# A change to a kernel

A Trainium2 kernel in raw Bass. Each change is traced through the code before it is run; then its result is given, and at the end why.

## The inputs

The reference program's inputs, by name, type and shape:

~~~text
L0_attn_x: float32 [8, 1024, 128]
L0_attn_W_in: float32 [512, 128]
L0_attn_conv_w: float32 [256, 4]
L0_attn_conv_b: float32 [256]
L0_attn_W_x: float32 [96, 256]
L0_attn_W_dt: float32 [256, 64]
L0_attn_b_dt: float32 [256]
L0_attn_A_log: float32 [256, 16]
L0_attn_Dp: float32 [256]
L0_attn_W_out: float32 [128, 256]
L0_ffn_Wqkv: float32 [384, 128]
L0_ffn_bqkv: float32 [384]
L0_ffn_Wo: float32 [128, 128]
L0_ffn_bo: float32 [128]
L0_ffn_g1: float32 [128]
L0_ffn_be1: float32 [128]
L0_ffn_g2: float32 [128]
L0_ffn_be2: float32 [128]
L0_ffn_Wg: float32 [8, 128]
L0_ffn_W1: float32 [8, 128, 512]
L0_ffn_b1: float32 [8, 512]
L0_ffn_W2: float32 [8, 512, 128]
L0_ffn_b2: float32 [8, 128]
~~~

## The kernel

This version passes the check below. Parts that the changes do not touch are left out, as marked.

~~~python
from contextlib import ExitStack
import concourse.bass as bass
from concourse import mybir
ALU = mybir.AluOpType
ACT = mybir.ActivationFunctionType
AX = mybir.AxisListType
F32 = mybir.dt.float32
BF16 = mybir.dt.bfloat16
I32 = mybir.dt.int32
P = 128
SEQS, LENGTH, D = 8, 1024, 128
DI, NST, RANK, TAPS = 256, 16, 64, 4
HEADS, HD, EXPERTS, DF = 4, 32, 8, 512
# ... lines 14 to 17 left out
CH = DI // P
# ... lines 19 to 21 left out
GROUPS, GT = 16, 4
# ... lines 23 to 25 left out
CAP = SEQS * LENGTH + P
ROW = 2 * D + 1
# ... lines 28 to 33 left out
def mamba(nc, sem, carrier, banks, pairs, sel, ident, half_neg, x, w_in_t, conv_rows, per_channel, w_x_t, w_dt_t, w_out_t, x1, c_rows, late_loads, s_late,
# ... lines 35 to 38 left out
    with ctx:
# ... lines 40 to 65 left out
        sp = front["xT"].rearrange("p (c l) -> p c l", c=CH)
# ... lines 67 to 79 left out
        at = 2 * 4 * ROW
# ... lines 81 to 165 left out
        def ring_of(g, n):
            return (parity(g) * len(DIAGONAL) + DIAGONAL.index(n)) % 2
        def two_before(g, n):
            i = DIAGONAL.index(n) - 2
# ... lines 170 to 181 left out
        def _(sp_):
            def load(dst, src, done):
                sp_.dma_start(dst, src).then_inc(done, 16)
# ... lines 185 to 237 left out
            def step(g):
                for n in range(NST):
# ... lines 240 to 244 left out
                    if n == 3 and not past(g, 1):
                        for dst, src in late_loads:
                            sp_.dma_start(dst, src).then_inc(s_late, 16)
# ... lines 248 to 280 left out
        def _(pe):
# ... lines 282 to 300 left out
            def z_turned(g):
# ... lines 302 to 306 left out
                for half in range(2):
                    if past(g, 1) and has(g + 1):
                        pe.wait_ge(s_xc, 2 * (g + 1) + 1 + half)
                    for j in (2 * half, 2 * half + 1):
                        l = TAPS - 1 + j * P
                        mm = pe.matmul((m1, m0)[half][:, j % 2 * DI:(j % 2 + 1) * DI], xnT[:, parity(g), l:l + P],
# ... lines 313 to 323 left out
            def turn_b(f):
# ... lines 325 to 327 left out
                elif past(f, 1):
# ... lines 329 to 346 left out
            def state_in(g, n):
# ... lines 348 to 361 left out
                if n in DIAGONAL:
                    pe.wait_ge(s_diag, g * len(DIAGONAL) + DIAGONAL.index(n) + 1)
                else:
                    pe.wait_ge(s_ub, g * (NST // 2) + n // 2 + 1)
                for c in range(CH):
                    if past(k, 2):
                        pe.wait_ge(s_scan, 2 * (k - 2) + c + 1)
                    for j in range(TT):
                        dst = ps_bx[n % 2 * CH + c][:, j * P:(j + 1) * P]
                        if n in DIAGONAL:
                            mm = pe.matmul(dst, uT[parity(g)][:, j, c * P:(c + 1) * P], bdiag[:, ring_of(g, n), j, :],
                                           start=True, stop=True)
                        else:
                            mm = pe.transpose(dst, ub[:, n // 2 % 2, j, c * P:(c + 1) * P], ident[:, :])
# ... lines 376 to 401 left out
            def t_project(t):
# ... lines 403 to 405 left out
                elif has(t + 1):
# ... lines 407 to 455 left out
            def step(g):
                for n in range(NST):
# ... lines 458 to 461 left out
                    elif has(g + 1):
# ... lines 463 to 528 left out
        def _(act):
            def root(out, var, s_out, count):
                act.activation(out[:, :], var, ACT.Ln, bias=eps[:, 0:1]).then_inc(s_out, 1)
                act.wait_ge(s_out, 2 * count + 1)
                act.activation(out[:, :], out[:, :], ACT.Exp, scale=-0.5).then_inc(s_out, 1)
            def f_root(f):
# ... lines 535 to 537 left out
                root(rstd, mv[:, :, 1], s_frstd, f)
            def t_root(t):
# ... lines 540 to 542 left out
                root(trstd, tsq[:, :], s_trstd, t)
            def f_norm(f):
# ... lines 545 to 547 left out
                for t in range(TT):
                    i = act.activation(xn[:, t, :], xin[:, t, :], ACT.Copy, scale=rstd[:, t:t + 1])
# ... lines 550 to 570 left out
            def skip(g):
# ... lines 572 to 574 left out
                for c in range(CH):
                    i = act.activation(xd[:, c, :], xc[parity(g)][:, c, :], ACT.Copy, scale=dpw[:, c:c + 1])
                i.then_inc(s_xd, 1)
            def z_gate(g):
                if past(g, 2):
                    act.wait_ge(s_gate, g - 1)
                for half in range(2):
                    act.wait_ge(s_z_mm, 2 * g + 1 + half)
                    act.activation(zsT[:, parity(g), 2 * half:2 * half + 2, :],
                                   (m1, m0)[half][:, :].rearrange("p (j d) -> p j d", j=2), ACT.Silu).then_inc(s_z, 1)
# ... lines 585 to 612 left out
            def decay(g, n):
# ... lines 614 to 618 left out
                for c in range(CH):
                    e = act.activation(abuf[:, n % RING, c, :], delta[parity(g)][:, c, :], ACT.Exp,
                                       scale=aneg[:, c, n:n + 1])
                e.then_inc(s_a, 1)
            def scaled(g, n):
# ... lines 624 to 628 left out
                for j in range(TT):
                    i = act.activation(ub[:, n // 2 % 2, j, :], uT[parity(g)][:, j, :], ACT.Copy,
                                       scale=bT[:, parity(g), j, n:n + 1])
# ... lines 632 to 637 left out
            def t_squares(t):
# ... lines 639 to 641 left out
                for j in range(TT):
                    i = act.activation(yg[:, 0, j * P:(j + 1) * P], m0[:, j * P:(j + 1) * P], ACT.Square, scale=D ** -0.5, accum_out=tsq[:, j:j + 1])
                i.then_inc(s_tstat, 1)
            def norm_ahead(j):
# ... lines 646 to 649 left out
                for i in range(TT):
                    c = (j * TT + i) * D
                    a = act.activation(front["xn"][:, c:c + D], front["xg"][:, c:c + D], ACT.Identity,
                                       bias=front["shift"][:, i:i + 1], scale=front["rstd"][:, i:i + 1])
# ... lines 654 to 689 left out
            def step(g):
                for n in range(NST):
# ... lines 692 to 697 left out
                    elif has(g + 1):
# ... lines 699 to 708 left out
                    if n % 2 == 1 and n < NST - 1:
                        scaled(g, n + 2)
                    elif n % 2 == 1 and has(g + 1):
                        scaled(g + 1, 1)
# ... lines 713 to 742 left out
            act.activation(aneg[:, :, :], aneg[:, :, :], ACT.Copy, scale=-1.0).then_inc(s_aneg, 1)
# ... lines 744 to 747 left out
            scaled(0, 1)
# ... lines 749 to 755 left out
        def _(dve):
# ... lines 757 to 781 left out
            def scan(g, n):
# ... lines 783 to 788 left out
                for c in (range(CH), reversed(range(CH)))[(n + 2) % NST in PRODUCT]:
                    if n in PRODUCT:
                        dve.wait_ge(s_bu, g * len(PRODUCT) + PRODUCT.index(n) + 1)
                    else:
                        dve.wait_ge(s_bx, made(g, n) + c + 1)
                    dve.tensor_tensor_scan(hbuf[:, n % RING, c, :], abuf[:, n % RING, c, :], ps_bx[n % 2 * CH + c][:, :],
                                           hstate[:, bass.ds(g * (NST * CH) + n * CH + c, 1)],
                                           ALU.mult, ALU.add).then_inc(s_scan, 1)
            def input_product(g, n):
                if n == 0:
                    dve.wait_ge(s_u, g + 1)
                dve.wait_ge(s_brep, g * len(PRODUCT) + PRODUCT.index(n) + 1)
# ... lines 801 to 811 left out
            def t_add(t):
# ... lines 813 to 816 left out
                for j in range(TT):
                    i = dve.scalar_tensor_tensor(out=x1t[:, j, :], in0=m0[:, j * P:(j + 1) * P], scalar=trstd[:, j:j + 1],
                                                 in1=xres[:, j, :], op0=ALU.mult, op1=ALU.add)
                i.then_inc(s_x1, 1)
            def stats_ahead(j):
# ... lines 822 to 827 left out
                dve.tensor_scalar(front["vare"][:, :], front["mv"][:, :, 1], EPS, None, ALU.add)
# ... lines 829 to 835 left out
            def fold_w1(e):
                dve.wait_ge(S["weights_summed"], e + 1)
                dve.scalar_tensor_tensor(out=w["w1"][:, e, :], in0=w["w1"][:, e, :], scalar=w["norm1"][:, 0:1],
                                         in1=ps_bx[e % 4][:, :], op0=ALU.mult, op1=ALU.add).then_inc(S["w1_folded"], 1)
            def v_ahead():
# ... lines 841 to 843 left out
                dve.tensor_tensor(front["vs"].rearrange("p (a i d) -> p a i d", a=2, i=TT)[:, 0],
                                  m1[:, :].rearrange("p (w d) -> p w d", w=TT),
                                  w["rows"][:, 0, :].unsqueeze(1).broadcast_to([P, TT, D]), ALU.add)\
# ... lines 847 to 856 left out
            def step(g):
                for n in range(NST):
# ... lines 859 to 862 left out
                    elif past(g, 1):
# ... lines 864 to 876 left out
            def split_biases():
                bres = ygT[0:EXPERTS, :, :].rearrange("p t d -> p (t d)")[:, 0:DF]
                bmid = x1t[0:EXPERTS, :, :].rearrange("p t d -> p (t d)")[:, 0:DF // 2].bitcast(BF16)
                first, parts = biases[:, 0:DF], bias_parts[:, 0:DF]
                dve.memset(bias_parts[:, :], 0.0)
                dve.tensor_scalar(first, first, 1.0 / D, None, ALU.mult).then_inc(bias_chain, 1)
                dve.wait_ge(bias_chain, 1)
                dve.tensor_copy(parts[0:EXPERTS, :], first).then_inc(bias_chain, 1)
                dve.wait_ge(bias_chain, 2)
                dve.tensor_tensor(bres, first, parts[0:EXPERTS, :], ALU.subtract).then_inc(bias_chain, 1)
# ... lines 887 to 906 left out
            dve.tensor_reduce(w_mean[:, :], w_out[:, :, :], AX.X, ALU.add).then_inc(s_wout, 1)
# ... lines 908 to 926 left out
        def _(pool):
# ... lines 928 to 933 left out
            def diagonal(g, n):
# ... lines 935 to 937 left out
                if past(g, 1) or DIAGONAL.index(n) >= 2:
# ... lines 939 to 987 left out
            def step(g):
                for n in range(NST):
# ... lines 990 to 997 left out
                    elif past(g, 1):
# ... lines 999 to 1001 left out
                    elif n == 0 and past(g, 1):
# ... lines 1003 to 1025 left out
QUADS = 18
TILES = 4 * QUADS
# ... lines 1028 to 1032 left out
def attention(nc, sem, carrier, banks, pairs, sel, ident, half_neg, w, shared, x1, v_rows, routed, expert_loads, sb, arena, front, S):
    ps_s, ps_p, ps_to, ps_ot = banks[0:4]
    a1 = banks[4]
    a0, a2 = banks[6:8]
# ... lines 1037 to 1041 left out
    before = sb("before", [P, P], BF16)
# ... lines 1043 to 1088 left out
    desti = sb("desti", [P, DEEP, GT], I32)
# ... lines 1090 to 1098 left out
    first = sb("first", [P, 1])
# ... lines 1100 to 1103 left out
    after = sb("place_after_done", [P, 1])
# ... lines 1105 to 1107 left out
    padi = sb("padi", [1, EXPERTS], I32)
    padf = sb("padf", [1, EXPERTS])
    x1_g = group_rows(x1)
    def due(s, q):
        j = (s - q) // 4
        return [j] if (s - q) % 4 == 0 and 0 <= j < GROUPS else []
# ... lines 1114 to 1117 left out
    def later(s, q, made):
        return [j for j in due(s, q) if j >= made]
    def sync(sp):
        def load_x(j):
# ... lines 1122 to 1127 left out
            if j == GROUPS // 2:
# ... lines 1129 to 1131 left out
        def load_pk(j):
# ... lines 1133 to 1135 left out
            if j == GROUPS // 2:
# ... lines 1137 to 1161 left out
        def load_pads(q):
# ... lines 1163 to 1167 left out
            _, end = nc.values_load_multi_w_load_instructions(
                padi[0:1, 4 * q:4 * q + 4], engines=[mybir.EngineType.SP], min_val=0, max_val=EXPERTS * CAP - P,
                skip_runtime_bounds_check_because="an expert's count is at most the number of rows")
            for e in range(4):
                sp.dma_start(routed[bass.ds(end[e], P), :], padrow[:, :]).then_inc(S["pad_scattered"], 16)
        def slot(s):
# ... lines 1174 to 1184 left out
            for j in due(s, 12):
# ... lines 1186 to 1190 left out
        return slot
    def tensor(pe):
# ... lines 1193 to 1214 left out
        def scores(j):
# ... lines 1216 to 1219 left out
            if j >= 3:
                pe.wait_ge(S["lsum_ready"], j - 2)
# ... lines 1222 to 1229 left out
        def turn_probs(j):
            pe.wait_ge(S["probs_ready"], j + 1)
            if j >= 1:
                pe.wait_ge(S["o_ready"], j)
# ... lines 1234 to 1244 left out
        def turn_o(j):
            pe.wait_ge(S["o_ready"], j + 1)
            if j >= 1:
                pe.wait_ge(S["oT_copied"], j)
# ... lines 1249 to 1251 left out
        def project_o(j):
            pe.wait_ge(S["oT_copied"], j + 1)
            if j == 0:
                pe.wait_ge(S["w1_folded"], EXPERTS)
            pe.wait_ge(S["max_subtracted"], min(j + 3, GROUPS))
            if j >= 1:
                pe.wait_ge(S["lsum_ready"], j)
# ... lines 1259 to 1297 left out
        def early_table(part):
# ... lines 1299 to 1301 left out
            elif part == 1:
# ... lines 1303 to 1312 left out
        def late_table(part):
            if part == 0:
                pe.wait_ge(S["carried"], 3 * GROUPS)
                pe.matmul(a2[:, 0:EXPERTS], ones[:, :], cum_h[:, :], start=True, stop=True).then_inc(S["table_summed"], 1)
            elif part == 1:
# ... lines 1318 to 1325 left out
        def slot(s):
            if s in (-5, -4):
                fold_gate(s + 5)
            for j in due(s, 0):
                scores(j)
            for j in due(s, 5):
                sum_values(j)
            for j in due(s, 10):
                project_o(j)
            for j in due(s, 3):
# ... lines 1336 to 1338 left out
            for j in due(s, 7):
# ... lines 1340 to 1344 left out
            for j in due(s, 17):
# ... lines 1346 to 1354 left out
        return slot
    def scalar(act):
        def b_norm(j):
# ... lines 1358 to 1361 left out
            for i in range(POOL_TILES, GT):
                a = act.activation(xn[:, j % 2, i, :], xg[:, j % 2, i, :], ACT.Identity,
                                   bias=shift[:, i:i + 1], scale=rstd[:, i:i + 1])
            a.then_inc(S["b_normed"], 1)
        def root(out, var, s_out, before):
            act.activation(out[:, :], var, ACT.Ln, bias=eps1[:, 0:1]).then_inc(s_out, 1)
            act.wait_ge(s_out, before + 1)
            act.activation(out[:, :], out[:, :], ACT.Exp, scale=-0.5).then_inc(s_out, 1)
        def b_root(j):
# ... lines 1371 to 1375 left out
            root(rstd, mv[:, :, 1], S["b_rstd"], roots(j))
        def r1_root(j):
# ... lines 1378 to 1381 left out
            root(rstd1, mv1[:, :, 1], S["r1_rstd"], 3 * j)
        def norm1(j):
# ... lines 1384 to 1386 left out
            for i in range(GT):
                a = act.activation(pk[:, j % DEEP, i, 0:D], r1[:, j % 2, i, :], ACT.Identity, bias=shift1[:, i:i + 1],
                                   scale=rstd1[:, i:i + 1])
# ... lines 1390 to 1406 left out
        def exponent(j):
            act.wait_ge(S["max_subtracted"], j + 1)
            if j >= 2:
                act.wait_ge(S["probs_transposed"], j - 1)
                act.wait_ge(S["summed"], j - 1)
            act.activation(pr[:, j % 2, :, :], sub[:, :, :].rearrange("p (i h) k -> p i (h k)", h=HEADS), ACT.Exp, scale=SCALE)\
# ... lines 1413 to 1419 left out
        def copy_oT(j):
# ... lines 1421 to 1423 left out
            act.activation(oT[:, :, :], ps_ot[:, :].rearrange("p (i q) -> p i q", i=GT), ACT.Copy)\
               .then_inc(S["oT_copied"], 1)
        def slot(s):
            for j in due(s, 4):
                copy_pT(j)
            for j in due(s, 2):
# ... lines 1430 to 1432 left out
            for j in due(s, 8):
# ... lines 1434 to 1441 left out
            for j in due(s, 12):
                r1_root(j)
            for j in due(s, 15):
                norm1(j)
        return slot
    def vector(dve):
# ... lines 1448 to 1456 left out
        def less_mean(out, mean, root, s_out, before, s_used, j):
            dve.wait_ge(s_out, before + 2)
            dve.wait_ge(s_used, j)
            dve.scalar_tensor_tensor(out=out[:, :], in0=mean, scalar=-1.0, in1=root[:, :],
                                     op0=ALU.mult, op1=ALU.mult).then_inc(s_out, 1)
        def b_shift(j):
            if j >= 3:
                dve.wait_ge(S["xn_by_pool"], j - 2)
            less_mean(shift, mv[:, :, 0], rstd, S["b_rstd"], roots(j), S["b_normed"], j)
        def r1_shift(j):
            less_mean(shift1, mv1[:, :, 0], rstd1, S["r1_rstd"], 3 * j, S["r1_normed"], j)
# ... lines 1468 to 1471 left out
        def copy_v(j):
# ... lines 1473 to 1475 left out
            for h in range(2):
                i = dve.tensor_tensor(vs[:, j % 2, 2 * h:2 * h + 2, :], wide(v_pair)[:, h, :, 0:D],
                                      w["rows"][:, 0, :].unsqueeze(1).broadcast_to([P, 2, D]), ALU.add)
            i.then_inc(S["v_copied"], 1)
        def logits_of_x(j):
# ... lines 1481 to 1483 left out
            if j >= DEEP:
                dve.wait_ge(S["lsum_ready"], j - DEEP + 1)
            for h in range(2):
                i = dve.tensor_tensor(lx[:, j % DEEP, 2 * h:2 * h + 2, :], wide(v_pair)[:, h, :, D:],
                                      consts_l[:, 0:1, :].broadcast_to([P, 2, EXPERTS]), ALU.add)
# ... lines 1489 to 1498 left out
        def norm_o(j):
            dve.wait_ge(S["probs_ready"], j + 1)
            dve.tensor_reduce(tot[:, :], pr[:, j % 2, :, :].rearrange("p i (h k) -> p (i h) k", k=BLK), AX.X, ALU.add)\
               .then_inc(S["summed"], 1)
            dve.wait_ge(S["summed"], j + 1)
# ... lines 1504 to 1508 left out
            dve.tensor_tensor(o[:, :, :].rearrange("p i (h e) -> p (i h) e", e=HD),
                              ps_to[:, :].rearrange("p (h e) -> p h e", e=HD),
                              rs[:, :].unsqueeze(2).broadcast_to([P, GT * HEADS, HD]), ALU.mult)\
               .then_inc(S["o_ready"], 1)
        def residual(j):
# ... lines 1514 to 1517 left out
            for h in range(2):
                i = dve.tensor_tensor(r1[:, j % 2, 2 * h:2 * h + 2, :], wide(o_pair)[:, h, :, 0:D],
                                      xb[:, j % DEEP, 2 * h:2 * h + 2, :], ALU.add)
            i.then_inc(S["r1_ready"], 1)
        def logits_of_o(j):
# ... lines 1523 to 1525 left out
            for h in range(2):
                i = dve.tensor_tensor(lsum[:, j % 2, 2 * h:2 * h + 2, :], wide(o_pair)[:, h, :, D:],
                                      lx[:, j % DEEP, 2 * h:2 * h + 2, :], ALU.add)
            i.then_inc(S["lsum_ready"], 1)
# ... lines 1530 to 1550 left out
        def place(j):
            dve.wait_ge(S["ranks_counted"], j + 1)
            dve.tensor_tensor(pose[:, :, :], a2[:, 0:GT * EXPERTS].rearrange("p (w e) -> p w e", w=GT),
                              shared["region"][:, :].unsqueeze(1).broadcast_to([P, GT, EXPERTS]), ALU.add)\
               .then_inc(S["row_ids"], 1)
            dve.tensor_reduce(picked[:, :], hot_h[:, :, :].rearrange("p w e -> p e w"), AX.X, ALU.add)\
               .then_inc(S["carried"], 1)
            dve.wait_ge(S["row_ids"], 5 * j + 1)
            dve.tensor_tensor(pose[:, :, :], pose[:, :, :], hot_h[:, :, :], ALU.mult).then_inc(S["row_ids"], 1)
            dve.wait_ge(S["carried"], 3 * j + 1)
            dve.tensor_tensor(cum[:, :], cum[:, :], picked[:, :], ALU.add).then_inc(S["carried"], 1)
            dve.wait_ge(S["row_ids"], 5 * j + 2)
            dve.tensor_reduce(dest[:, :], pose[:, :, :], AX.X, ALU.add).then_inc(S["row_ids"], 1)
            dve.wait_ge(S["carried"], 3 * j + 2)
            dve.tensor_copy(cum_h[:, :], cum[:, :]).then_inc(S["carried"], 1)
            dve.wait_ge(S["row_ids"], 5 * j + 3)
            if j >= DEEP:
                dve.wait_ge(S[f"rows_scattered{j % DEEP}"], 16 * GT * (j // DEEP))
            dve.tensor_copy(desti[:, j % DEEP, :], dest[:, :]).then_inc(S["row_ids"], 1)
            dve.tensor_copy(pk[:, j % DEEP, :, 2 * D].bitcast(I32), shared["ids"][:, j * GT:(j + 1) * GT])\
               .then_inc(S["row_ids"], 1)
            dve.wait_ge(S["row_ids"], 5 * j + 5)
            dve.sem_inc(S["dest_ready"], 1)
        def fold_gate_columns():
            scale = w["norm1"][:, 0:1]
            dve.tensor_scalar(gate[:, :], w["wg"][:, :], scale, None, ALU.mult)
# ... lines 1577 to 1589 left out
        def split_second_biases():
            chain, parts, second = S["gap_chain"], w["bias_parts"][:, DF:], w["biases"][:, DF:]
            dve.tensor_tensor(second, second, w["rows"][0:EXPERTS, 3, :], ALU.add).then_inc(chain, 1)
# ... lines 1593 to 1607 left out
        at, at128, full128 = (shared["place"][:, i:i + 1] for i in range(3))
        def early_table(part):
# ... lines 1610 to 1613 left out
            elif part == 1:
# ... lines 1615 to 1617 left out
                dve.tensor_tensor_scan(tend[:, :], onesr[:, :], early[:, :], 0.0, ALU.mult, ALU.add).then_inc(chain, 1)
                dve.wait_ge(chain, 3)
                dve.tensor_scalar(full[:, :], tend[:, :], at, None, ALU.is_le)
                dve.tensor_tensor(over[:, :], early[:, :], tend[:, :], ALU.subtract)
                dve.scalar_tensor_tensor(out=part_[:, :], in0=tend[:, :], scalar=at, in1=early[:, :], op0=ALU.is_le,
                                         op1=ALU.mult).then_inc(chain, 1)
                dve.wait_ge(chain, 4)
                dve.tensor_reduce(te[:, :], full[:, :], AX.X, ALU.add)
                dve.tensor_scalar(over[:, :], over[:, :], float(EARLY_TILES), 0.0, ALU.add, ALU.max)
                dve.tensor_reduce(tfirst[:, :], part_[:, :], AX.X, ALU.add).then_inc(chain, 1)
            elif part == 2:
                dve.wait_ge(chain, 5)
                dve.tensor_tensor(trow[:, :], at, tfirst[:, :], ALU.subtract)
                dve.tensor_scalar(first[:, :], te[:, :], float(CAP), None, ALU.mult)
# ... lines 1632 to 1634 left out
                dve.tensor_tensor(after[:, :], at, done[:, 0:1], ALU.add).then_inc(chain, 1)
                dve.tensor_scalar(trow[:, :], trow[:, :], float(P), None, ALU.mult).then_inc(chain, 1)
                dve.wait_ge(chain, 8)
                dve.tensor_tensor(cols[:, 1:2], trow[:, :], first[:, :], ALU.add).then_inc(chain, 1)
# ... lines 1639 to 1643 left out
        def late_table(part):
            chain = S["table_chain"]
            tiles = ps_s[:, 0:EXPERTS]
            if part == 0:
                dve.wait_ge(S["table_summed"], 4)
                dve.tensor_scalar(more[:, :], a2[:, 0:EXPERTS], at128, None, ALU.is_gt).then_inc(chain, 1)
                dve.tensor_tensor(padf[:, :], a2[0:1, 0:EXPERTS], shared["region"][0:1, :], ALU.add).then_inc(chain, 1)
                dve.wait_ge(chain, 2)
                dve.tensor_copy(padi[:, :], padf[:, :]).then_inc(chain, 1)
            elif part == 1:
# ... lines 1654 to 1657 left out
                dve.tensor_tensor_scan(tend[:, :], onesr[:, :], rest[:, :], 0.0, ALU.mult, ALU.add).then_inc(chain, 1)
                dve.wait_ge(chain, 5)
                dve.tensor_scalar(full[:, :], tend[:, :], at, None, ALU.is_le)
                dve.scalar_tensor_tensor(out=part_[:, :], in0=tend[:, :], scalar=at, in1=weight[:, :], op0=ALU.is_le,
                                         op1=ALU.mult).then_inc(chain, 1)
                dve.wait_ge(chain, 6)
                dve.tensor_reduce(te[:, :], full[:, :], AX.X, ALU.add)
                dve.tensor_reduce(tfirst[:, :], part_[:, :], AX.X, ALU.add).then_inc(chain, 1)
            elif part == 2:
# ... lines 1667 to 1669 left out
                dve.tensor_scalar(first[:, :], te[:, :], float(CAP), None, ALU.mult)
                dve.tensor_scalar(cols[:, 0:1], te[:, :], float(EXPERTS - 1), None, ALU.min).then_inc(chain, 1)
                dve.wait_ge(chain, 8)
                dve.scalar_tensor_tensor(out=cols[:, 1:2], in0=trow[:, :], scalar=live[:, 0:1], in1=first[:, :],
                                         op0=ALU.mult, op1=ALU.add).then_inc(chain, 1)
# ... lines 1675 to 1679 left out
        def slot(s):
            if s == -9:
                fold_gate_columns()
            for j in due(s, 6):
                norm_o(j)
            for j in due(s, 1):
# ... lines 1686 to 1689 left out
            for j in due(s, 11):
# ... lines 1691 to 1693 left out
            for j in due(s, 13):
# ... lines 1695 to 1697 left out
            for j in due(s, 16):
                choose(j)
            for j in due(s, 18):
                place(j)
# ... lines 1702 to 1717 left out
        return slot
    def gpsimd(pool):
# ... lines 1720 to 1725 left out
        pool.tensor_copy(padrow[:, 2 * D:].bitcast(I32), shared["ids"][:, GT * GROUPS:]).then_inc(S["masks_made"], 1)
        def row(i):
            return w["rows"][:, i, :].unsqueeze(1).broadcast_to([P, GT, D])
        def norm_part(j):
# ... lines 1730 to 1733 left out
            for i in range(POOL_TILES):
                a = pool.tensor_scalar(xn[:, j % 2, i, :], xg[:, j % 2, i, :], rstd[:, i:i + 1], shift[:, i:i + 1],
                                       ALU.mult, ALU.add)
            a.then_inc(S["xn_by_pool"], 1)
        def with_bias(j):
# ... lines 1739 to 1743 left out
            pool.tensor_tensor(xb[:, j % DEEP, :, :], xn[:, j % 2, :, :], row(1), ALU.add)\
                .then_inc(S["xb_ready"], 1)
        def scale_logits(j):
            pool.wait_ge(S["lsum_ready"], j + 1)
# ... lines 1748 to 1753 left out
            pool.tensor_tensor(lg[:, j % 2, :, :], lg[:, j % 2, :, :],
                               consts_l[:, 1:2, :].broadcast_to([P, GT, EXPERTS]), ALU.add).then_inc(S["lg_ready"], 1)
        def scatter(j):
            pool.wait_ge(S["dest_ready"], j + 1)
            pool.wait_ge(S[f"pk_x1_loaded{j % DEEP}"], 16 * GT * (j // DEEP + 1))
            pool.wait_ge(S["r1_normed"], j + 1)
            pool.sem_inc(carrier, 1)
            for i in range(GT):
                pool.indirect_dma_start(
                    out=routed[:, :], out_offset=bass.IndirectOffsetOnAxis(ap=desti[:, j % DEEP, i:i + 1], axis=0),
                    in_=pk[:, j % DEEP, i, :], in_offset=None).then_inc(S[f"rows_scattered{j % DEEP}"], 16)
        def slot(s):
            for j in later(s, -6, 2):
                norm_part(j)
            for j in due(s, 14):
                scale_logits(j)
            for j in due(s, -3):
                with_bias(j)
            for j in due(s, 21):
                scatter(j)
        return slot
    return S, (sync, tensor, scalar, vector, gpsimd)
def experts(nc, sem, banks, sel, ident, half_neg, w, shared, carrier, routed, out, sb, arena, R):
    RINGS = 8
# ... lines 1778 to 1781 left out
    ps_yt, ps_h, ps_f = banks[6], banks[4:6], (banks[2], banks[3], banks[1])
    rows = arena[:, :].rearrange("p (r i d) -> p r i d", r=RINGS, i=4)
# ... lines 1784 to 1786 left out
    scaled = sb("rows_scaled", [P, 4, D])
    summed = sb("rows_and_expert", [P, 2, 4, D])
    zn = sb("zn", [P, 2, 4, D])
    zg = sb("zg", [P, 4, D])
    z = sb("z", [P, 2, 4, D])
    z_out = sb("z_out", [P, 2, 4, D])
    res = sb("res", [P, 2, 4, D])
    tokens = sb("tokens", [P, 2, 4], I32)
    stat_a = sb("d_stat_a", [P, 4, 6])
    mv_a = sb("d_mv_a", [P, 4, 2])
    stat_b = sb("d_stat_b", [P, 4, 6])
    mv_b = sb("d_mv_b", [P, 4, 2])
    eps = sb("d_eps", [P, 1])
    rstd = [sb(f"d_rstd_{c}", [P, 4]) for c in "ab"]
    shift = [sb(f"d_shift_{c}", [P, 4]) for c in "ab"]
    names = """w1_loaded0 w1_loaded1 w1_loaded2 w1_loaded3 y_transposed yT_copied hidden_summed
        hidden_ready expert_summed eps_set stats_a stats_b roots_a roots_b zn_ready zg_ready z_ready z_out_ready
        res_ready out_scattered0 out_scattered1"""
    S = {n: sem("D_" + n) for n in names.split()}
# ... lines 1806 to 1814 stand in the diff
        _, four = nc.values_load_multi_w_load_instructions(
            shared["tiles"][0:1, table, 4 * q:4 * q + 4], engines=[engine], min_val=0, max_val=top,
            skip_runtime_bounds_check_because="the table is clamped to this range where it is made")
        return four
    def sync(sp):
        def load_rows(q):
            if q == 0:
                sp.wait_ge(R["early_chain"], EARLY_STEPS)
                for i in range(4):
                    sp.wait_ge(R[f"rows_scattered{i}"], 16 * 4 * len(range(i, EARLY_GROUPS, 4)))
                    sp.sem_inc(carrier, 1)
            if 4 * q == EARLY_TILES:
                sp.wait_ge(R["table_chain"], TABLE_STEPS)
                sp.wait_ge(R["pad_scattered"], 16 * (EXPERTS + 1))
                sp.sem_inc(carrier, 1)
                for i in range(4):
                    sp.wait_ge(R[f"rows_scattered{i}"], 16 * 4 * GROUPS // 4)
                    sp.sem_inc(carrier, 1)
            first = quad_of(1, q, mybir.EngineType.SP, EXPERTS * CAP)
            if q < 4:
                sp.wait_ge(R["scores"], GROUPS - 1 + q // 2)
                sp.sem_inc(carrier, 1)
            elif q < RINGS:
                sp.wait_ge(R["values_summed"], GROUPS - 3 + q // 2)
                sp.sem_inc(carrier, 1)
            else:
                sp.wait_ge(S["res_ready"], 2 * (q - RINGS + 1))
                sp.sem_inc(carrier, 1)
            for i in range(tiles_of(q)):
                sp.dma_start(rows[:, q % RINGS, i, :], routed[bass.ds(first[i], P), :])\
                  .then_inc(S[f"w1_loaded{i}"] if q == 0 else s_rows[q % 4], 16)
        def load_w1(t):
            q, i = divmod(t, 4)
            if t == 0:
                sp.wait_ge(R["w1_folded"], EXPERTS)
                sp.sem_inc(carrier, 1)
                sp.wait_ge(R["early_chain"], EARLY_STEPS)
# ... lines 1852 to 1854 left out
                sp.wait_ge(S["hidden_summed"], t - W1_RING + 1)
                sp.sem_inc(carrier, 1)
            sp.dma_start(w1[:, t % W1_RING, :], w["w1"][:, bass.ds(e[t], 1), :].rearrange("p o f -> p (o f)"))\
              .then_inc(S[f"w1_loaded{t % W1_RING}"], 16)
        e = []
        def slot(s):
            if s == -4:
                load_w1(0)
                load_rows(0)
                for t in range(1, W1_RING):
                    load_w1(t)
            for t in tile(s, -2):
                if t >= W1_RING:
                    load_w1(t)
                if t % 4 == (3 if t == EARLY_TILES - 1 else 1) and t // 4 + 1 < QUADS and t != EARLY_TILES - 3:
# ... lines 1870 to 1876 stand in the diff
        def turn_y(t):
            q, i = divmod(t, 4)
            if q == 0:
                pe.wait_ge(S[f"w1_loaded{i}"], 32)
            elif i == 0:
                pe.wait_ge(s_rows[q % 4], 16 * sum(tiles_of(r) for r in range(q % 4 or 4, q + 1, 4)))
            if t == 0:
                pe.wait_ge(R["q_copied"], GROUPS)
            else:
                pe.wait_ge(S["yT_copied"], t)
            pe.transpose(ps_yt[:, 0:P], rows[:, q % RINGS, i, 0:D], ident[:, :])\
              .then_inc(S["y_transposed"], 1)
        def hidden(t):
            if t == 0:
                pe.wait_ge(R["lx_ready"], GROUPS)
            if t >= 2:
                pe.wait_ge(S["hidden_ready"], t - 1)
            pe.wait_ge(S[f"w1_loaded{t % W1_RING}"], 16 * (t // W1_RING + 2))
            pe.wait_ge(S["yT_copied"], t + 1)
            for k in range(DF // P):
                mm = pe.matmul(ps_h[t % 2][:, k * P:(k + 1) * P],
                               w1[:, t % W1_RING, k * P:(k + 1) * P],
                               yT[:, t % YT_RING, :], start=True, stop=True)
            mm.then_inc(S["hidden_summed"], 1)
        def outward(t):
            q, i = divmod(t, 4)
            if t == 0:
                pe.wait_ge(R["early_chain"], EARLY_STEPS)
                pe.wait_ge(R["experts_loaded"], 16)
                pe.wait_ge(R["gap_chain"], 12)
            if t == EARLY_TILES:
# ... lines 1908 to 1918 stand in the diff
            for k in range(DF // P):
                mm = pe.matmul(dst, hT[:, t % 2, k, :],
                               w["w2"][:, bass.ds(e[t], 1), k, :].rearrange("p o d -> p (o d)"),
                               start=False, stop=k == DF // P - 1)
            mm.then_inc(S["expert_summed"], 1)
        def slot(s):
            for t in tile(s, 0):
                turn_y(t)
            for t in tile(s, 1):
                hidden(t)
            for t in tile(s, 2):
                outward(t)
        return slot
    def scalar(act):
        def copy_yT(t):
            act.wait_ge(S["y_transposed"], t + 1)
            if t >= YT_RING:
                act.wait_ge(S["expert_summed"], t - YT_RING + 1)
            act.activation(yT[:, t % YT_RING, :], ps_yt[:, 0:P], ACT.Identity, bias=1.0)\
               .then_inc(S["yT_copied"], 1)
        def relu(t):
            act.wait_ge(S["hidden_summed"], t + 1)
            if t >= 2:
                act.wait_ge(S["expert_summed"], t - 1)
            act.activation(hT[:, t % 2, :, :], ps_h[t % 2][:, :].rearrange("p (k t) -> p k t", t=P), ACT.Relu)\
               .then_inc(S["hidden_ready"], 1)
        def root(n, s_stats, s_out, s_used, q):
            act.wait_ge(s_stats, (4, 2)[n] * (q + 1))
            if q >= 1:
                act.wait_ge(s_used, q)
            if q == 0:
                act.wait_ge(S["eps_set"], 1)
            act.activation(rstd[n][:, :], (mv_a, mv_b)[n][:, :, 1], ACT.Ln, bias=eps[:, 0:1]).then_inc(s_out, 1)
            act.wait_ge(s_out, ROOT_STEPS * q + 1)
            act.activation(rstd[n][:, :], rstd[n][:, :], ACT.Exp, scale=-0.5).then_inc(s_out, 1)
        def norm_a(q, half):
            if half == 0:
# ... lines 1956 to 2001 stand in the diff
            dve.wait_ge(s_out, ROOT_STEPS * q + 2)
            if q >= 1:
# ... lines 2004 to 2027 stand in the diff
            stats(lambda i: summed[:, q % 2, i, :], stat_a, mv_a, S["stats_a"], 4 * q + 2, S["roots_a"], q)
# ... lines 2029 to 2035 stand in the diff
            dve.tensor_tensor(zg[:, 0:n, :], zn[:, q % 2, 0:n, :], row(4, n), ALU.mult).then_inc(S["zg_ready"], 1)
            dve.wait_ge(S["zg_ready"], q + 1)
            if q >= 2:
                dve.wait_ge(S["z_out_ready"], q - 1)
            dve.tensor_tensor(z[:, q % 2, 0:n, :], zg[:, 0:n, :], row(5, n), ALU.add).then_inc(S["z_ready"], 1)
# ... lines 2041 to 2085 stand in the diff
          consts, ids, out):
    x1 = nc.dram_tensor("x1_rows", [SEQS * LENGTH, D], F32, kind="Internal").ap()
    c_rows = nc.dram_tensor("c_rows", [2, NST, HALF], F32, kind="Internal").ap()
    v_rows = nc.dram_tensor("v_rows", [2, GT * P, D], F32, kind="Internal").ap()
    routed = nc.dram_tensor("routed", [EXPERTS * CAP + P, ROW], F32, kind="Internal").ap()
    with ExitStack() as ctx:
        def sb(name, shape, dt=F32):
            return ctx.enter_context(nc.sbuf_tensor(name, shape, dt))
        def sem(name):
            return ctx.enter_context(nc.semaphore(name))
        pairs = [ctx.enter_context(nc.psum_tensor(f"bank_pair{i}", [P, 2, 512], F32)) for i in range(4)]
        banks = [pairs[i // 2][:, i % 2, :] for i in range(8)]
        sel = sb("sel", [96, EXPERTS, P], BF16)
        ident = sb("ident", [P, P])
        half_neg = sb("half_neg", [P, 4])
        w = {"wqk": sb("w_qkv", [P, 3 * D + EXPERTS]), "bqk": sb("b_qk", [P, 2]), "wo": sb("w_o", [P, D + EXPERTS]),
             "wo_rows": sb("w_o_rows", [P, D]),
             "wg": sb("w_g", [P, EXPERTS]), "rows": sb("row_params", [P, 6, D]),
# ... lines 2104 to 2106 left out
        idt = sb("idt", [P, ids.shape[1]], I32)
        at, shared = 0, {"ids": idt, "tiles": sb("tiles_of_experts", [1, 2, TILES], I32)}
        for name, n in TABLE:
            shared[name] = table[:, at:at + n]
            at += n
        late = [(w["wqk"][:, 0:3 * D], wqkv_t), (w["bqk"][:, :], bqk), (w["wo"][:, 0:D], wo_t), (w["wo_rows"][:, :], wo_rows), (w["wg"][:, :], wg_t),
                (w["rows"][:, :, :].rearrange("p i d -> p (i d)"), rows.partition_broadcast(P)),
# ... lines 2114 to 2121 left out
        front.update(x1t=sb("x1t", [P, GT, D]), stat=sb("b_stat", [P, GT, 6]), mv=sb("b_mv", [P, GT, 2]), mask_l=sb("mask_l", [POS, P], BF16),
                     mask_r=sb("mask_r", [POS, GT * HEADS, BLK], BF16))
# ... lines 2124 to 2126 left out
        names = """masks_cleared masks_made cleared kz_cleared x1_stored xg_loaded0 xg_loaded1 b_stats b_variance b_rstd b_normed xn_by_pool
            b_transposed xT_copied q_projected k_projected q_copied k_copied v_projected v_copied v_stored vbd_loaded0 vbd_loaded1
            xb_ready gap_chain weights_summed w1_folded scores max_found max_subtracted probs_ready probs_transposed pT_copied values_summed summed sums_inverted
            o_ready o_transposed oT_copied
            attn_projected r1_ready r1_stats r1_rstd lx_ready lsum_ready lg_ready r1_normed pk_x1_loaded0 pk_x1_loaded1
# ... lines 2132 to 2134 left out
        S = {n: sem("B_" + n) for n in names.split()}
        mamba(nc, sem, carrier, banks, pairs, sel, ident, half_neg, x, w_in_t, conv_rows, per_channel, w_x_t, w_dt_t, w_out_t, x1, c_rows, late, s_late,
# ... lines 2137 to 2139 left out
        routes, attend = attention(nc, sem, carrier, banks, pairs, sel, ident, half_neg, w, shared, x1, v_rows, routed,
                                   expert_loads, sb, arena, front, S)
        expert = experts(nc, sem, banks, sel, ident, half_neg, w, shared, carrier, routed, out, sb, arena, routes)
        block = ctx.enter_context(nc.Block())
        @block.sync
        def _(sp):
# ... lines 2146 to 2150 left out
        def _(pe):
# ... lines 2152 to 2156 left out
        def _(act):
# ... lines 2158 to 2162 left out
        def _(dve):
# ... lines 2164 to 2168 left out
        def _(pool):
# ... lines 2170 to 2174 left out
TABLE = (("order", EXPERTS), ("region", EXPERTS), ("place", 3))
def kernel(**inputs):
# ... lines 2177 to 2185 left out
    cols = {"order": np.tile(EXPERTS - np.arange(EXPERTS), (P, 1)),
            "region": np.tile(CAP * np.arange(EXPERTS), (P, 1)),
            "place": p[:, None] * np.array([[1, P, P]]) + np.array([[0, 0, P]])}
    consts = np.concatenate([cols[name] for name, _ in TABLE], 1).astype(np.float32)
    ids = p[:, None] % SEQS * LENGTH + p[:, None] // SEQS * GT + np.arange(GROUPS * GT)[None, :] // GT * (GT * P // SEQS) + np.arange(GROUPS * GT)[None, :] % GT
    ids = np.concatenate([ids, np.full((P, 1), 1 << 20)], 1).astype(np.int32)
    arrays = {
# ... lines 2193 to 2204 left out
        "rows": np.concatenate([a["L0_ffn_bqkv"][2 * D:]] + [a["L0_ffn_" + n] for n in ("bo", "g1", "be1", "g2", "be2")]),
# ... lines 2206 to 2219 left out
~~~

## The check

Each version is built for the chip and then run in the instruction-level simulator with its race detector on. The run must end, and the outputs must be finite and agree with the reference within bounds. A version can fail by a data race, a semaphore race, a deadlock, NaN or inf, wrong values, a read of memory that it has not written, or a refusal by the build. The simulator fills memory that was never written with NaN and refuses most reads of bytes that still belong to an earlier tile.

## Change 1, to the kernel above

~~~diff
--- before.py
+++ after.py
@@ -1806,9 +1806,26 @@
     s_rows = [sem(f"D_rows_loaded{i}") for i in range(4)]
     def tiles_of(q):
         return min(4, WORK - 4 * q)
-    def due(s, slot):
-        q = (s - slot) // 4
-        return [q] if (s - slot) % 4 == 0 and 0 <= q < QUADS else []
+    UNITS = [(4 * q, 4) for q in range(16)] + [(64, 2), (66, 2), (68, 1), (69, 1), (70, 1)]
+    STAGES = ("scale", "add", "root_a", "shift_a", "norm_a0", "norm_a1", "affine", "stats_b", "root_b", "shift_b",
+              "norm_b0", "norm_b1", "out")
+    USUAL = dict(zip(STAGES, (-1, 0, 1, 2, 2, 3, 4, 5, 6, 7, 8, 9, 10)))
+    NEARER = dict(zip(STAGES, (-1, 0, 1, 2, 2, 3, 4, 4, 5, 6, 6, 7, 8)))
+    CLOSE = dict(zip(STAGES, (-1, 0, 1, 1, 1, 1, 2, 2, 3, 3, 3, 4, 5)))
+    def tiles_in(u):
+        return UNITS[u][1]
+    def place(u):
+        q, i = divmod(UNITS[u][0], 4)
+        return q, i, i + UNITS[u][1]
+    def due(s, stage):
+        def at(u):
+            first, n = UNITS[u]
+            return first + n + 2 + (USUAL if u < 12 else NEARER if u == 12 else CLOSE)[stage]
+        return [u for u in range(len(UNITS)) if at(u) == s]
+    def bank_of(u):
+        return ps_f[u % 3] if u < 19 else (banks[0], banks[7])[u - 19]
+    def scattered_before(u):
+        return 16 * sum(tiles_in(v) for v in range(u % 2, u, 2))
     def tile(s, slot):
         return [s - slot] if 0 <= s - slot < WORK else []
     def quad_of(table, q, engine, top):
@@ -1870,7 +1887,7 @@
                     load_rows(t // 4 + 1)
             if s == TILES + 19:
                 for i in range(2):
-                    sp.wait_ge(S[f"out_scattered{i}"], 16 * sum(tiles_of(q) for q in range(i, QUADS, 2)))
+                    sp.wait_ge(S[f"out_scattered{i}"], 16 * sum(tiles_in(u) for u in range(i, len(UNITS), 2)))
         return slot
     def tensor(pe):
         e = []
@@ -1908,11 +1925,14 @@
                 pe.wait_ge(R["table_chain"], TABLE_STEPS)
             if i == 0:
                 e.extend(quad_of(0, q, mybir.EngineType.PE, EXPERTS - 1))
-                if q < 3:
-                    pe.wait_ge(R[("o_ready", "oT_copied", "lsum_ready")[q]], GROUPS)
-                else:
-                    pe.wait_ge(S["stats_a"], 4 * (q - 2))
-            dst = ps_f[q % 3][:, i * D:(i + 1) * D]
+            u = [f for f, _ in UNITS].index(t) if t in [f for f, _ in UNITS] else None
+            if u is not None and u < 3:
+                pe.wait_ge(R[("o_ready", "oT_copied", "lsum_ready")[u]], GROUPS)
+            elif u is not None and u < 19:
+                pe.wait_ge(S["stats_a"], 4 * (u - 2))
+            u = [f <= t < f + n for f, n in UNITS].index(True)
+            i = t - UNITS[u][0]
+            dst = bank_of(u)[:, i * D:(i + 1) * D]
             pe.matmul(dst, sel[:, bass.ds(e[t], 1), :].rearrange("p o t -> p (o t)"), w["bias_parts"][:, DF:],
                       start=True, stop=False)
             pe.wait_ge(S["hidden_ready"], t + 1)
@@ -1956,46 +1976,54 @@
                 act.wait_ge(S["roots_a"], ROOT_STEPS * (q + 1))
                 if q >= 2:
                     act.wait_ge(S["zg_ready"], q - 1)
-            for i in range(2 * half, min(2 * half + 2, tiles_of(q))):
+            for i in range(2 * half, min(2 * half + 2, tiles_in(q))):
                 a = act.activation(zn[:, q % 2, i, :], summed[:, q % 2, i, :], ACT.Identity,
                                    bias=shift[0][:, i:i + 1], scale=rstd[0][:, i:i + 1])
-            if half == 1:
+            if half == (tiles_in(q) - 1) // 2:
                 a.then_inc(S["zn_ready"], 1)
         def norm_b(q, half):
             if half == 0:
                 act.wait_ge(S["roots_b"], ROOT_STEPS * (q + 1))
                 if q >= 2:
                     act.wait_ge(S["res_ready"], 2 * (q - 1))
-            for i in range(2 * half, min(2 * half + 2, tiles_of(q))):
+            for i in range(2 * half, min(2 * half + 2, tiles_in(q))):
                 a = act.activation(z_out[:, q % 2, i, :], z[:, q % 2, i, :], ACT.Identity,
                                    bias=shift[1][:, i:i + 1], scale=rstd[1][:, i:i + 1])
-            if half == 1:
+            if half == (tiles_in(q) - 1) // 2:
                 a.then_inc(S["z_out_ready"], 1)
         def slot(s):
+            for u in due(s, "root_a"):
+                if u > 12:
+                    root(0, S["stats_a"], S["roots_a"], S["zn_ready"], u)
             for t in tile(s, 0):
                 copy_yT(t)
             for t in tile(s, 1):
                 relu(t)
             for half in range(2):
-                for q in due(s, 14 + half):
-                    norm_b(q, half)
-                for q in due(s, 8 + half):
-                    norm_a(q, half)
-            for q in due(s, 7):
-                root(0, S["stats_a"], S["roots_a"], S["zn_ready"], q)
-            for q in due(s, 12):
-                root(1, S["stats_b"], S["roots_b"], S["z_out_ready"], q)
+                for u in due(s, f"norm_b{half}"):
+                    if u <= 12 or half == 1:
+                        norm_b(u, half)
+                for u in due(s, f"norm_a{half}"):
+                    norm_a(u, half)
+            for u in due(s, "root_a"):
+                if u <= 12:
+                    root(0, S["stats_a"], S["roots_a"], S["zn_ready"], u)
+            for u in due(s, "root_b"):
+                root(1, S["stats_b"], S["roots_b"], S["z_out_ready"], u)
+            for u in due(s, "norm_b0"):
+                if u > 12:
+                    norm_b(u, 0)
         return slot
     def vector(dve):
         def stats(src, stat, mv, s_bn, at, s_used, q):
-            for i in range(tiles_of(q)):
+            for i in range(tiles_in(q)):
                 b = dve.bn_stats(stat[:, i, :], src(i))
             b.then_inc(s_bn, 1)
             dve.wait_ge(s_bn, at + 1)
             dve.sem_inc(carrier, 1)
             if q >= 1:
                 dve.wait_ge(s_used, ROOT_STEPS * q)
-            for i in range(tiles_of(q)):
+            for i in range(tiles_in(q)):
                 b = dve.bn_aggr(mv[:, i, :], stat[:, i, :])
             b.then_inc(s_bn, 1)
         def less_mean(n, s_out, s_used, q):
@@ -2004,24 +2032,26 @@
                 dve.wait_ge(s_used, q)
             dve.scalar_tensor_tensor(out=shift[n][:, :], in0=(mv_a, mv_b)[n][:, :, 0], scalar=-1.0, in1=rstd[n][:, :],
                                      op0=ALU.mult, op1=ALU.mult).then_inc(s_out, 1)
-        def scale_rows(q):
-            n = tiles_of(q)
+        def scale_rows(u):
+            q, i, last = place(u)
+            n = last - i
             if q == 0:
-                for i in range(4):
-                    dve.wait_ge(S[f"w1_loaded{i}"], 32)
+                for k in range(4):
+                    dve.wait_ge(S[f"w1_loaded{k}"], 32)
             else:
                 dve.wait_ge(s_rows[q % 4], 16 * sum(tiles_of(r) for r in range(q % 4 or 4, q + 1, 4)))
-                dve.wait_ge(S["stats_a"], 4 * q)
-            dve.tensor_tensor(scaled[:, 0:n, :], rows[:, q % RINGS, 0:n, 0:D],
+                dve.wait_ge(S["stats_a"], 4 * u)
+            dve.tensor_tensor(scaled[:, 0:n, :], rows[:, q % RINGS, i:last, 0:D],
                               w["rows"][:, 2, :].unsqueeze(1).broadcast_to([P, n, D]), ALU.mult)\
                .then_inc(S["stats_a"], 1)
-        def add_rows(q):
-            n = tiles_of(q)
-            dve.wait_ge(S["expert_summed"], 4 * q + n)
-            dve.wait_ge(S["stats_a"], 4 * q + 1)
-            if q >= 2:
-                dve.wait_ge(S["zn_ready"], q - 1)
-            dve.tensor_tensor(summed[:, q % 2, 0:n, :], ps_f[q % 3][:, 0:n * D].rearrange("p (i d) -> p i d", i=n),
+        def add_rows(u):
+            q, i, last = place(u)
+            n = last - i
+            dve.wait_ge(S["expert_summed"], 4 * q + last)
+            dve.wait_ge(S["stats_a"], 4 * u + 1)
+            if u >= 2:
+                dve.wait_ge(S["zn_ready"], u - 1)
+            dve.tensor_tensor(summed[:, u % 2, 0:n, :], bank_of(u)[:, 0:n * D].rearrange("p (i d) -> p i d", i=n),
                               scaled[:, 0:n, :], ALU.add).then_inc(S["stats_a"], 1)
         def stats_a(q):
             dve.wait_ge(S["stats_a"], 4 * q + 2)
@@ -2029,7 +2059,7 @@
         def row(i, n):
             return w["rows"][:, i, :].unsqueeze(1).broadcast_to([P, n, D])
         def affine(q):
-            n = tiles_of(q)
+            n = tiles_in(q)
             dve.wait_ge(S["zn_ready"], q + 1)
             if q >= 1:
                 dve.wait_ge(S["z_ready"], q)
@@ -2041,45 +2071,50 @@
         def stats_b(q):
             dve.wait_ge(S["z_ready"], q + 1)
             stats(lambda i: z[:, q % 2, i, :], stat_b, mv_b, S["stats_b"], 2 * q, S["roots_b"], q)
-        def add_x1(q):
-            n = tiles_of(q)
-            dve.wait_ge(S["z_out_ready"], q + 1)
-            if q >= 2:
-                dve.wait_ge(S[f"out_scattered{q % 2}"], 64 * (q // 2))
-            dve.tensor_copy(tokens[:, q % 2, 0:n], rows[:, q % RINGS, 0:n, 2 * D].bitcast(I32)).then_inc(S["res_ready"], 1)
-            dve.tensor_tensor(res[:, q % 2, 0:n, :], z_out[:, q % 2, 0:n, :], rows[:, q % RINGS, 0:n, D:2 * D], ALU.add)\
+        def add_x1(u):
+            q, i, last = place(u)
+            n = last - i
+            dve.wait_ge(S["z_out_ready"], u + 1)
+            if u >= 2:
+                dve.wait_ge(S[f"out_scattered{u % 2}"], scattered_before(u))
+            dve.tensor_copy(tokens[:, u % 2, 0:n], rows[:, q % RINGS, i:last, 2 * D].bitcast(I32)).then_inc(S["res_ready"], 1)
+            dve.tensor_tensor(res[:, u % 2, 0:n, :], z_out[:, u % 2, 0:n, :], rows[:, q % RINGS, i:last, D:2 * D], ALU.add)\
                .then_inc(S["res_ready"], 1)
         def slot(s):
             if s == -4:
                 dve.memset(eps[:, :], EPS).then_inc(S["eps_set"], 1)
-            for q in due(s, 13):
-                less_mean(1, S["roots_b"], S["z_out_ready"], q)
-            for q in due(s, 8):
-                less_mean(0, S["roots_a"], S["zn_ready"], q)
-            for q in due(s, 6):
-                add_rows(q)
-                stats_a(q)
-            for q in due(s, 5):
-                scale_rows(q)
-            for q in due(s, 16):
-                add_x1(q)
-            for q in due(s, 10):
-                affine(q)
-            for q in due(s, 11):
-                stats_b(q)
+            for u in due(s, "shift_b"):
+                if u <= 12:
+                    less_mean(1, S["roots_b"], S["z_out_ready"], u)
+            for u in due(s, "shift_a"):
+                less_mean(0, S["roots_a"], S["zn_ready"], u)
+            for u in due(s, "add"):
+                add_rows(u)
+                stats_a(u)
+            for u in due(s, "scale"):
+                scale_rows(u)
+            for u in due(s, "out"):
+                add_x1(u)
+            for u in due(s, "shift_b"):
+                if u > 12:
+                    less_mean(1, S["roots_b"], S["z_out_ready"], u)
+            for u in due(s, "affine"):
+                affine(u)
+            for u in due(s, "stats_b"):
+                stats_b(u)
         return slot
     def gpsimd(pool):
         def scatter(q):
             pool.wait_ge(S["res_ready"], 2 * q + 2)
             pool.sem_inc(carrier, 1)
-            for i in range(tiles_of(q)):
+            for i in range(tiles_in(q)):
                 pool.indirect_dma_start(
                     out=out[:, :], out_offset=bass.IndirectOffsetOnAxis(ap=tokens[:, q % 2, i:i + 1], axis=0),
                     in_=res[:, q % 2, i, :], in_offset=None, bounds_check=SEQS * LENGTH - 1,
                     oob_is_err=False).then_inc(S[f"out_scattered{q % 2}"], 16)
         def slot(s):
-            for q in due(s, 16):
-                scatter(q)
+            for u in due(s, "out"):
+                scatter(u)
         return slot
     return sync, tensor, scalar, vector, gpsimd
 def build(nc, x, w_in_t, conv_rows, per_channel, w_x_t, w_dt_t, w_out_t, wqkv_t, bqk, wo_t, wo_rows, wg_t, rows, biases, norm1, w1, w2,
~~~

### Trace

1. The diff, in order.
   - Hunk 1: `due` now takes a stage name. `UNITS`, three offset tables, `tiles_in`, `place`, `bank_of` and `scattered_before` are new.
   - Hunk 2: the final wait on `out_scattered` sums over units.
   - Hunk 3: `outward` picks its PSUM bank and waits by unit. Banks 0 and 7 are added for u19 and u20.
   - Hunk 4: `norm_a` and `norm_b` increment on `(tiles_in(q) - 1) // 2`; the ACT slot order changes.
   - Hunk 5: `stats` and `scale_rows`/`add_rows` index `rows`, `scaled`, `summed` and `bank_of(u)` by unit.
   - Hunks 6 and 7: `affine` and `add_x1` by unit, with `tokens`, `res`, `out_scattered`; DVE slot order changes; Pool scatters by unit.

2. Units. u0 to u15 are quads; u16=(64,2), u17=(66,2), u18=(68,1), u19=(69,1), u20=(70,1): 71 tiles. `WORK` is defined on an unprinted line. Eight experts over 64 full tiles give at most 71, which matches 18 quads with the last at 3, so the total is consistent. For u<12, `first + n + 2` is 4q+6, and `USUAL` gives 5, 6, 7, 8, 8, 9, 10, 11, 12, 13, 14, 15, 16: the old slots exactly.

3. Slots at the tail, with bases u12=54, u13=58, u14=62, u15=66, u16=68, u17=70, u18=71, u19=72, u20=73. With `CLOSE`, root_a, shift_a and both norm_a halves are at base+1, affine and stats_b at +2, root_b, shift_b and norm_b0 at +3, norm_b1 at +4, out at +5. The last out is slot 78, below the final wait at 91.

4. Does norm_b1 run before norm_b0 for u>12? norm_b0 is issued at the end of slot base+3, and norm_b1 in the half loop of base+4. For u13 these are slots 61 and 62, so half 0, which holds the `roots_b` wait, comes first. For n of 1 or 2, `(n-1)//2` is 0: half 0 increments once, half 1 has an empty range and never touches `a`. One increment per unit holds.

5. PSUM banks. For 3 ≤ u < 19 PE waits `stats_a` ≥ `4 * (u - 2)`, which is all four increments of units 0 to u-3. u18 uses `ps_f[0]`, last used by u15; the wait is 64, so u15's add has finished. u17 waits 60, unit 14, same bank index 2. `add_rows` waits `expert_summed` ≥ `4 * q + last` (u17: 64+4=68, u18: 69), so no matmul is still writing the unit's bank. A later `start=True` in that bank clears bits, not data, as the Trainium skill's PSUM page states, so finished tiles of the unit survive.

6. Are banks 0 and 7 free at t=69 and 70, with no wait of their own? `ps_yt` is bank 6, `ps_h` banks 4 and 5, `ps_f` banks 1 to 3. Bank 0 was `ps_s` and bank 7 `a2`; their last printed users are the late table's. PE waits `table_chain` ≥ `TABLE_STEPS` at `t == EARLY_TILES`, a quad boundary of 68 or less. The DVE reads `more` and `padf` of `a2` count on that chain. The `ps_s` read lies in left-out lines but feeds `tend` through `rest`, which increments the same chain. Attention's softmax reads of bank 0 are behind `max_subtracted`, which PE waits on in `project_o`. Nothing printed leaves an open reader.

7. `stats_a` counting: scale, add, bn_stats and bn_aggr make four per unit, and scale(u+1) must follow stats_a(u). The DVE slot runs add before scale. Slot 70 runs add(17), then scale(18), whose wait is 72 = 4·18. Slots 71 and 72 repeat this for 18/19 and 19/20. Each earlier add(u-1) has therefore finished reading `scaled`.

8. Could the compressed tail deadlock? Slot 71: ACT issues root_a(17), which needs stats_a(17) from DVE slot 70. DVE 71 runs shift_a(17), then add(18), whose aggregate waits `roots_a` ≥ 54, supplied by that shift. ACT norm_a(17) follows the shift, then root_b(16), then norm_b(16). DVE shift_b(16), placed after out(15), meets that root. No circle arises.

9. Slot 73: ACT root_a(19), norm_a(19), root_b(17), norm_b(17); DVE shift_a(19), add(20), out(16), shift_b(17), affine(18), stats_b(18). add(20) needs 71 experts, whose outward(70) is PE slot 72, and `zn_ready` ≥ 19, from norm_a(18) at slot 72. stats_b(18) needs `roots_b` ≥ 54, given by shift_b(17) just before. norm_b(17) needs `res_ready` ≥ 32, units 0 to 15, out(15) at slot 71.

10. Slots 75 and 76: norm_b(19) needs `res_ready` ≥ 36, so out(17), which DVE 75 issues before shift_b(19). out(17) needs norm_b(17) from ACT 73. norm_b(20) needs 38, so out(18), likewise ahead of shift_b(20) in slot 76. Had shift_b preceded out in these two slots, it still would need only ACT's root and the norm_b before it; there the order has no cycle either way. The middle changeover also closes: ACT 61 runs norm_b(12, 1) before root_b(13), which waits `z_out_ready` ≥ 13.

11. Single buffers `rstd`, `shift`, `mv_a`, `mv_b`. root(u) waits `s_used` ≥ u, so the prior norm has read them; stats waits `ROOT_STEPS * q`, so the previous less_mean has read `mv`. Between bn_aggr(u-1) and bn_stats(u) on `stat_b`, shift_b(u-1) always stands on DVE (u18: slot 73, same slot, earlier), and it waits for ACT's root, which waited for that aggregate. Short units compute roots on stale columns of `mv`, written by earlier units, hence finite and unused.

12. Parity rings. `summed` for u waits `zn_ready` ≥ u-1, i.e. norm_a(u-2) done; `zn` waits `zg_ready` ≥ u-1 (u19: affine(17), DVE 72, against ACT 73). `z` waits `z_out_ready` ≥ u-1. `tokens` and `res` wait `scattered_before(u)`: u=2 gives 64, u=16 gives 512, u=18 gives 544, the complete earlier total of that parity, so no partial DMA count can satisfy it.

13. `rows` slices: u16 takes 0:2 and u17 2:4 of ring 0; u18 to u20 take 0:1, 1:2, 2:3 of ring 1. `s_rows` waits are 256 and 16·19=304, full totals. `load_rows(17)` waits `res_ready` ≥ 20, units 0 to 9, where units still equal quads. Operand shapes stay legal, with one PSUM input in the add.

14. The riskiest new access is the unguarded matmul into banks 0 and 7 for u19 and u20; `pe.wait_ge(R["table_chain"], TABLE_STEPS)` closes it. The reordered tail keeps every producer ahead of its consumer. The forecast is a pass, with residual doubt on unprinted users of those two banks.

Verdict before the run: it passes the check (chance of passing: 86 in 100).

### Result

The version passed the check. It also gave the right result on a Trainium2 chip.

## Why change 1 passed

A near version failed with a data race:

~~~text
PsumBankConflict: PSUM bank conflict (core 0): DVE READ(bank_pair1) and the earlier PE WRITE(bank_pair1) both use PSUM bank 3, partitions 0-31, and nothing orders them: the earlier instruction is PE instruction #6338 and engine DVE is only synchronized with PE instructions through #6331.
Prior Instruction I-19714 :  PE Matmult out=[dt.float32@bank_pair1_set+768:[[1024, 128], [1, 128]]] in=[dt.float32@w_2_set:R[PE_tmp_19712][[4096, 128], [1, 128]], dt.float32@hT_set:[[1024, 128], [1, 128]]] start_tensor_calc=False stop_tensor_calc=False tile_size=(128, 128) tile_position=(0, 0) 
[cut]
~~~

From that version to this one:

~~~diff
--- before.py
+++ after.py
@@ -1823,4 +1823,6 @@
             return first + n + 2 + (USUAL if u < 12 else NEARER if u == 12 else CLOSE)[stage]
         return [u for u in range(len(UNITS)) if at(u) == s]
+    def bank_of(u):
+        return ps_f[u % 3] if u < 19 else (banks[0], banks[7])[u - 19]
     def scattered_before(u):
         return 16 * sum(tiles_in(v) for v in range(u % 2, u, 2))
@@ -1924,9 +1926,12 @@
             if i == 0:
                 e.extend(quad_of(0, q, mybir.EngineType.PE, EXPERTS - 1))
-                if q < 3:
-                    pe.wait_ge(R[("o_ready", "oT_copied", "lsum_ready")[q]], GROUPS)
-                else:
-                    pe.wait_ge(S["stats_a"], 4 * (q - 2))
-            dst = ps_f[q % 3][:, i * D:(i + 1) * D]
+            u = [f for f, _ in UNITS].index(t) if t in [f for f, _ in UNITS] else None
+            if u is not None and u < 3:
+                pe.wait_ge(R[("o_ready", "oT_copied", "lsum_ready")[u]], GROUPS)
+            elif u is not None and u < 19:
+                pe.wait_ge(S["stats_a"], 4 * (u - 2))
+            u = [f <= t < f + n for f, n in UNITS].index(True)
+            i = t - UNITS[u][0]
+            dst = bank_of(u)[:, i * D:(i + 1) * D]
             pe.matmul(dst, sel[:, bass.ds(e[t], 1), :].rearrange("p o t -> p (o t)"), w["bias_parts"][:, DF:],
                       start=True, stop=False)
@@ -2047,5 +2052,5 @@
             if u >= 2:
                 dve.wait_ge(S["zn_ready"], u - 1)
-            dve.tensor_tensor(summed[:, u % 2, 0:n, :], ps_f[q % 3][:, i * D:last * D].rearrange("p (i d) -> p i d", i=n),
+            dve.tensor_tensor(summed[:, u % 2, 0:n, :], bank_of(u)[:, 0:n * D].rearrange("p (i d) -> p i d", i=n),
                               scaled[:, 0:n, :], ALU.add).then_inc(S["stats_a"], 1)
         def stats_a(q):
~~~

The easiest break is a split quad. Tiles 64 to 67 now form two units, and DVE adds tiles 64 and 65 while PE computes 66 and 67. `dve.wait_ge(S["expert_summed"], 4 * q + last)` puts the add behind the matmuls of the unit's own tiles and of earlier ones only, and no wait on PE holds the next unit's matmuls back until that add, so the two units must not share a bank. The line that ensures this is `return ps_f[u % 3] if u < 19 else (banks[0], banks[7])[u - 19]`: u16 gets `ps_f[1]`, u17 `ps_f[2]`, u18 `ps_f[0]`, and u19 and u20 banks 0 and 7.

The near version chose `ps_f[q % 3]` on both engines. For q=16 that is `ps_f[1]`, bank 3. The matmul in the message writes at +768 = 512 + 2·128, the third tile slot of that bank, which fits tile 66. The DVE reader is likely u16's add over columns 0 to 255; its instruction is cut from the message. Disjoint columns did not help: the PSUM skill page and the message both make the unit of conflict the bank and quadrant.

Reuse of the three `ps_f` banks is held by `pe.wait_ge(S["stats_a"], 4 * (u - 2))`, and banks 0 and 7 by the earlier `table_chain` wait. The changed version passed the simulator and a chip; the near version on a chip was not run.

The trace in hindsight. The forecast was right. Step 5 decided it, but its reason is thin: "so no matmul is still writing the unit's bank" follows only because `bank_of(u)` moves the next unit elsewhere. The same `expert_summed` wait did not save the near version. One false step: step 1, "Hunk 5: `stats` and"; the edits to `stats` stand in hunk 4. The slots, semaphore counts and sums of steps 2 to 13 recount correctly. Step 6 rests on left-out lines: the value of `EARLY_TILES` and the late table's read of `ps_s`. The result settles that doubt about banks 0 and 7 for the run made.

To carry over. When a PSUM-backed group is split so that one engine drains the first part while PE still fills the next, check that the parts lie in different banks; a completion wait on the drained part and disjoint columns do not suffice.
